# A change to a kernel

A Trainium2 kernel in Tile for eight cores. Each change is traced through the code before it is run; then its result is given, and at the end why.

## The inputs

From the reference program:

~~~python
kernel_name = 'mk_recurrent_d2_jaxref_r4_f5de78'
~~~

The reference program's inputs, by name, type and shape, before any split over the cores:

~~~text
L0_attn_x: bfloat16 [8, 512, 256]
L0_attn_w_qkv: bfloat16 [768, 256]
L0_attn_w_swiglu: bfloat16 [512, 256]
L0_attn_w_out: bfloat16 [256, 256]
L0_ffn_router_w1: bfloat16 [256, 128]
L0_ffn_router_w2: bfloat16 [128, 16]
L0_ffn_w1: bfloat16 [16, 256, 512]
L0_ffn_w2: bfloat16 [16, 256, 512]
L0_ffn_w3: bfloat16 [16, 512, 256]
L1_attn_ln_scale: bfloat16 [256]
L1_attn_ln_bias: bfloat16 [256]
L1_attn_wq: bfloat16 [256, 256]
L1_attn_wk: bfloat16 [256, 256]
L1_attn_wv: bfloat16 [256, 256]
L1_ffn_Wr: bfloat16 [256, 8]
L1_ffn_rb: bfloat16 [8]
L1_ffn_W1: bfloat16 [8, 256, 512]
L1_ffn_W2: bfloat16 [8, 512, 256]
L1_ffn_W3: bfloat16 [8, 256, 512]
L1_ffn_Ws1: bfloat16 [256, 512]
L1_ffn_Ws2: bfloat16 [512, 256]
L1_ffn_Ws3: bfloat16 [256, 512]
~~~

## The kernel

This version passes the check below. Parts that the changes do not touch are left out, as marked.

~~~python
import contextlib
import concourse.bass as bass
import concourse.tile as tile
from concourse import mybir
from concourse.libnrt import PhysicalAddress, logical_to_physical_core_id
from concourse.masks import make_identity
from concourse.replica_groups import get_dma_mask_from_physical
BF = mybir.dt.bfloat16
F32 = mybir.dt.float32
I32 = mybir.dt.int32
A = mybir.AluOpType
AF = mybir.ActivationFunctionType
AX = mybir.AxisListType
P = 128
def input_shard_spec():
    return {"L0_attn_x": (("core_a", "core_b", "hbm"), None, None)}
WHY = "counts, indices masked to 3 bits and a flag cannot leave their ranges"
class LazyWts:
    def __init__(self, lst, r):
        self.lst, self.r = lst, r
    def __getitem__(self, j):
        return self.lst[self.r][j]
def rev(ap, n):
    pat = [list(s) for s in ap.ap]
    return bass.AP(ap.tensor, ap.offset + (n - 1), [pat[0], [-1, n]])
def kernel(tc, ins, outs):
    nc = tc.nc
    V, S, T, G, SP = nc.vector, nc.scalar, nc.tensor, nc.gpsimd, nc.sync
    out = outs[0]
    ins = {k: v[:] for k, v in ins.items()}
    with tc.sbuf_pool(name="const", bufs=1) as cp, tc.sbuf_pool(name="work", bufs=1) as wp, tc.sbuf_pool(name="we", bufs=8) as wep:
        cur_pool = [wp]
        def W(shape, dt, name):
            return cur_pool[0].tile(shape, dt, name=name, tag=name)
# ... lines 35 to 40 left out
        wq_r = cp.tile([P, 6, 256], BF, name="wq_r")
        SP.dma_start(out=wq_r[:], in_=ins["L0_attn_w_qkv"].rearrange("(j p) d -> p j d", p=P))
        rw1 = cp.tile([P, 2, 128], BF, name="rw1")
        SP.dma_start(out=rw1[:], in_=ins["L0_ffn_router_w1"].rearrange("(k p) f -> p k f", p=P))
        rw2 = cp.tile([P, 32], BF, name="rw2")
        V.memset(rw2[:], 0.0)
        SP.dma_start(out=rw2[:, 0:16], in_=ins["L0_ffn_router_w2"])
        wsg_r = cp.tile([P, 4, 256], BF, name="wsg_r")
        SP.dma_start(out=wsg_r[:], in_=ins["L0_attn_w_swiglu"].rearrange("(j p) d -> p j d", p=P))
        wo_r = cp.tile([P, 2, 256], BF, name="wo_r")
        SP.dma_start(out=wo_r[:], in_=ins["L0_attn_w_out"].rearrange("(j p) d -> p j d", p=P))
        ew = []
        def load_pair(s1_, s2_, s3_):
            ts = []
            for nm, s_, pat in (("w1s", s1_, 0), ("w2s", s2_, 0), ("w3s", s3_, 1)):
                n = s_.shape[0]
                t_ = wep.tile([P, 2, 1024], BF, name=nm, tag=nm)
                if pat == 0:
                    v_ = t_[:, 0:n].rearrange("p e (k f) -> p e k f", k=2)
                else:
                    v_ = t_[:, 0:n].rearrange("p e (k f) -> p e k f", k=4)
                SP.dma_start(out=v_, in_=s_.rearrange("e (k p) f -> p e k f", p=P))
                ts.append(v_)
            return ts
# ... lines 65 to 67 left out
        wqk = cp.tile([P, 2, 2, 256], BF, name="wqk")
        SP.dma_start(out=wqk[:, 0], in_=ins["L1_attn_wq"].rearrange("(k p) e -> p k e", p=P))
        SP.dma_start(out=wqk[:, 1], in_=ins["L1_attn_wk"].rearrange("(k p) e -> p k e", p=P))
        wv = cp.tile([P, 2, 256], BF, name="wv")
        SP.dma_start(out=wv[:], in_=ins["L1_attn_wv"].rearrange("(k p) e -> p k e", p=P))
        lnT = cp.tile([P, 2, 2], BF, name="lnT")
# ... lines 74 to 76 left out
        lnTf = cp.tile([P, 2, 2], F32, name="lnTf")
        G.tensor_copy(lnTf[:], lnT[:])
        lnb = cp.tile([P, 2, 256], BF, name="lnb")
        SP.dma_start(out=lnb[:, 0], in_=ins["L1_attn_ln_scale"].partition_broadcast(P))
        SP.dma_start(out=lnb[:, 1], in_=ins["L1_attn_ln_bias"].partition_broadcast(P))
        rbb = cp.tile([P, 8], BF, name="rbb")
        SP.dma_start(out=rbb[:], in_=ins["L1_ffn_rb"].partition_broadcast(P))
        wr = cp.tile([P, 2, 8], BF, name="wr")
# ... lines 85 to 88 left out
        ident = cp.tile([P, P], BF, name="ident")
        make_identity(nc, ident[:])
        ones = cp.tile([P, P], BF, name="ones")
        V.memset(ones[:], 1.0)
        tri = cp.tile([P, P], BF, name="tri")
# ... lines 94 to 96 left out
        iota1 = cp.tile([P, 1, 64], BF, name="iota1")
        G.iota(iota1[:, 0, :], pattern=[[1, 64]], base=1, channel_multiplier=0, allow_small_or_imprecise_dtypes=True)
        S.preload_act_table_set("natural_log_exp_and_others")
        cst = cp.tile([P, 4], F32, name="cst")
        V.memset(cst[:, 0:1], 1e-6)
        V.memset(cst[:, 1:2], 1.1920929e-07)
        V.memset(cst[:, 2:3], 1.0)
        hmask = cp.tile([P, 8], F32, name="hmask")
        V.tensor_reduce(hmask[:], ident[:].rearrange("p (h d) -> p h d", d=16), AX.X, A.add)
        emask = cp.tile([P, 2], F32, name="emask")
        V.tensor_reduce(emask[:], hmask[:].rearrange("p (j t) -> p t j", t=2), AX.X, A.add)
        rev7 = cp.tile([1, 8], F32, name="rev7")
        G.iota(rev7[:], pattern=[[-1, 8]], base=7, channel_multiplier=0, allow_small_or_imprecise_dtypes=True)
        mhalf = cp.tile([P, 16], F32, name="mhalf")
        V.memset(mhalf[:], -0.5)
        V.memset(mhalf[:, 12:16], 0.125)
        def rsq(o, i):
            G.tensor_tensor(out=o, in0=i, in1=mhalf[:, 0 : i.shape[-1]], op=A.pow)
        def ln_stats(src, name):
            st = W([P, 4, 6], F32, name + "st")
            mv = W([P, 4, 2], F32, name + "mv")
            for i in range(4):
                V.bn_stats(out=st[:, i], in_=src[:, i])
                V.bn_aggr(out=mv[:, i], in_=st[:, i])
            return mv
        with tc.psum_pool(name="ps0", bufs=8) as pp, tc.sbuf_pool(name="work0", bufs=1) as wp0, tc.sbuf_pool(
            name="rot0", bufs=2
        ) as rp:
            cur_pool[0] = wp0
            def PS(shape, dt=F32):
                return pp.tile(shape, dt, name="ps", tag="ps")
            with tc.manual_schedule(engines={mybir.EngineType.Activation, mybir.EngineType.PE}):
                EPS = 1.1920929e-07
                mv = ln_stats(xt, "l0")
                vv = W([P, 8], F32, "vv")
                V.tensor_scalar(vv[:, 0:4], mv[:, :, 1], 1e-5, None, A.add)
                V.tensor_scalar(vv[:, 4:8], mv[:, :, 1], 1.0 + EPS, EPS * 1e-5, A.mult, A.add)
                rr = W([P, 8], F32, "rr")
                lrr = W([P, 8], F32, "lrr")
                S.activation(lrr[:], vv[:], AF.Ln)
                S.activation(rr[:], lrr[:], AF.Exp, scale=-0.5)
                S.preload_act_table_set("exp_and_others")
                xn = W([P, 4, 256], BF, "xn")
                for i in range(4):
                    V.tensor_scalar(xn[:, i], xt[:, i], mv[:, i, 0:1], rr[:, i : i + 1], A.subtract, A.mult)
                wqT = cp.tile([P, 2, 768], BF, name="wqT")
                wsgT = cp.tile([P, 2, 512], BF, name="wsgT")
                woT = cp.tile([P, 2, 256], BF, name="woT")
                for k in range(2):
                    t = PS([P, 6, 128], BF)
                    for j in range(6):
                        T.transpose(t[:, j], wq_r[:, j, k * 128 : k * 128 + 128], ident[:])
                    S.copy(wqT[:, k], t[:].rearrange("p j c -> p (j c)"))
                xnT = W([P, 2, 512], BF, "xnT")
                t = PS([P, 2, 4, 128], BF)
                for i in range(4):
                    for k in range(2):
# ... lines 154 to 156 left out
                for k in range(2):
                    for j in range(4):
                        T.transpose(t[:, k, j], wsg_r[:, j, k * 128 : k * 128 + 128], ident[:])
                V.tensor_copy(wsgT[:].rearrange("p k c -> p (k c)"), t[:].rearrange("p k j c -> p (k j c)"))
                hp = PS([P, 512])
                for k in range(2):
                    T.matmul(hp[:], rw1[:, k], xnT[:, k], start=k == 0, stop=k == 1)
                hth = W([P, 512], BF, "hth")
                S.activation(hth[:], hp[:], AF.Tanh, scale=0.5)
                S.preload_act_table_set("natural_log_exp_and_others")
                hs = W([P, 512], BF, "hs")
                V.scalar_tensor_tensor(hs[:], hth[:], 1.0, hp[:], A.add, A.mult)
                lg = PS([64, 256])
                def logits():
                    t = PS([P, 2, 2, 128], BF)
                    for k in range(2):
                        for j in range(2):
                            T.transpose(t[:, k, j], wo_r[:, j, k * 128 : k * 128 + 128], ident[:])
                    V.tensor_copy(woT[:].rearrange("p k c -> p (k c)"), t[:].rearrange("p k j c -> p (k j c)"))
                    for h in range(2):
                        T.matmul(lg[32 * h : 32 * h + 32], rw2[:], hs[:, h * 256 : h * 256 + 256], start=True, stop=True)
# ... lines 178 to 187 left out
                ncc = W([P, 4, 2], F32, "ncc")
                G.tensor_scalar(ncc[:, :, 0], cc[:], -1.0, None, A.mult)
                G.tensor_copy(ncc[:, :, 1], cc[:])
                G.tensor_tensor(c2[:], ncc[:], ncc[:], A.mult)
                G.tensor_scalar(c2[:], c2[:], 1.0 / 256, None, A.mult)
                junk = W([P, 256], BF, "junk")
                qks = []
                for ii in range(2):
                    vps = PS([P, 2, 256])
                    s2 = slice(2 * ii, 2 * ii + 2)
                    for h in range(2):
                        i = 2 * ii + h
                        qk = PS([P, 2, 256])
                        qks.append(qk)
                        for k in range(2):
                            T.matmul(
                                qk[:].rearrange("p a c -> p (a c)"),
                                xnT[:, k, i * 128 : i * 128 + 128],
                                wqT[:, k, 0:512],
                                start=k == 0,
                                stop=k == 1,
# ... lines 209 to 233 left out
                def cumsum(i):
                    c = PS([P, 2, 256])
                    cs.append(c)
                    for j in range(i):
                        T.matmul(c[:].rearrange("p a c -> p (a c)"), ones[:], wkv[:, j], start=j == 0, stop=False)
                    T.matmul(c[:].rearrange("p a c -> p (a c)"), tri[:], wkv[:, i], start=i == 0, stop=True)
# ... lines 240 to 269 left out
                def denom(i):
                    den = rp.tile([P, 256], F32, name="den", tag="den", bufs=4)
                    S.activation(den[:], cs[i][:, 0], AF.Ln, bias=cst[:, 0:1])
                    kvs = rp.tile([P, 256], BF, name="kvs", tag="kvs", bufs=4)
                    S.copy(kvs[:], cs[i][:, 1])
                    G.tensor_tensor(den[:], den[:], lnq[:, i], A.add)
                    dens.append((den, kvs))
                def gated(i):
                    den, kvs = dens[i]
                    y1 = rp.tile([P, 256], BF, name="y1", tag="y1")
                    S.activation(y1[:], den[:], AF.Exp, scale=-1.0)
                    G.tensor_tensor(yy[:, i], kvs[:], y1[:], A.mult)
# ... lines 282 to 312 left out
                def selh(hf):
                    for i in range(4):
                        V.tensor_tensor(
                            Sel[:, i, 8 * hf : 8 * hf + 8],
                            iota1[:].to_broadcast([P, 8, 64]),
                            posm[:, i, 8 * hf : 8 * hf + 8].unsqueeze(2).to_broadcast([P, 8, 64]),
                            A.is_equal,
                        )
# ... lines 321 to 347 left out
                ST = W([P, 8, 4, 128], BF, "ST")
                def STH(hf):
                    ts = [PS([P, 2, 4, 128], BF) for _ in range(2)]
                    for i in range(4):
                        for q in range(4):
                            T.transpose(
                                ts[q // 2][:, q % 2, i],
                                Sel[:, i, 8 * hf + 2 * q : 8 * hf + 2 * q + 2].rearrange("p e j -> p (e j)"),
                                ident[:],
                            )
                    for a in range(2):
                        V.tensor_copy(ST[:, 4 * hf + 2 * a : 4 * hf + 2 * a + 2], ts[a][:])
# ... lines 360 to 376 left out
                def GU(q):
# ... lines 378 to 392 left out
                    sg = rp.tile([P, 2, 4, 64], BF, name="sg0", tag="sg0")
                    S.activation(sg[:], g[:], AF.Silu)
                    hh = rp.tile([P, 2, 4, 64], BF, name="hh0", tag="hh0")
# ... lines 396 to 410 left out
                def CB(q):
                    for i in range(4):
                        T.matmul(
                            cmb[i // 2][:, i % 2],
                            ST[:, q, i],
                            Yw[:, q],
                            start=q == 0 and i % 2 == 0,
                            stop=q == 7 and i % 2 == 1,
                        )
# ... lines 420 to 439 left out
                for fb in range(2):
# ... lines 441 to 446 left out
                    th = rp.tile([P, 512], BF, name="th5", tag="th5")
# ... lines 448 to 474 left out
                x1 = wp.tile([P, 4, 256], F32, name="x1")
                sx = wp.tile([P, 4], F32, name="sx")
                sq = wp.tile([P, 4], F32, name="sq")
                for ii in range(2):
                    th = rp.tile([P, 2, 256], BF, name="th6", tag="th6")
                    S.activation(th[:], cmb[ii][:], AF.Silu)
                    b = rp.tile([P, 2, 256], BF, name="b6", tag="b6")
# ... lines 482 to 491 left out
                V.scalar_tensor_tensor(
                    junk3[:], x1[:, 3], 1.0, x1[:, 3], A.mult, A.mult, accum_out=sq[:, 3:4]
                )
        with tc.sbuf_pool(name="work1", bufs=1) as wp1, tc.sbuf_pool(
            name="rot1", bufs=2
        ) as rp, contextlib.ExitStack() as es:
            cur_pool[0] = wp1
            every = [wep.tile([P, 2, 1024], BF, name=nm, tag=nm) for nm in ("w1s", "w2s") * 2]
            cc_ = es.enter_context(
                tc.collective(replica_groups=[list(range(8))], shared_outs=[e[:] for e in every], sems=14)
            )
            xn1 = W([P, 4, 256], BF, "xn1")
            zn = W([P, 4, 256], BF, "zn")
            xn2 = W([P, 4, 256], BF, "xn2")
            x1T = W([P, 2, 512], BF, "x1T")
            x2T = W([P, 2, 512], BF, "x2T")
# ... lines 508 to 511 left out
            wsel = W([P, 4, 8], F32, "wsel")
            yacc = W([P, 4, 256], F32, "yacc")
            att = W([P, 4, 256], BF, "att")
            flgi = W([1, 32], I32, "flgi")
            G.memset(va[:], 1.0)
            with tc.psum_pool(name="psc", bufs=2) as pc, tc.psum_pool(name="psf", bufs=4) as pf:
                def PF(shape, dt=F32):
                    return pf.tile(shape, dt, name="pf", tag="pf")
                def expert(wts, chunks, fac, silu=False, late=0):
                    hT = rp.tile([P, 4, 512], BF, name="hT1", tag="hT1")
                    gs = {}
                    def gate(fb):
                        g = PF([P, 512])
                        for k in range(2):
                            T.matmul(g[:], wts[1][:, k, fb * 128 : fb * 128 + 128], x1T[:, k], start=k == 0, stop=k == 1)
                        th = rp.tile([P, 512], BF, name="th7", tag="th5")
                        if silu:
                            S.activation(th[:], g[:], AF.Silu)
                            a = th
                        else:
                            S.activation(th[:], g[:], AF.Tanh, scale=0.5)
                            if fb < late:
                                a = (th, g)
                            else:
                                a = rp.tile([P, 512], BF, name="a7", tag="a5")
                                V.scalar_tensor_tensor(a[:], th[:], 1.0, g[:], A.add, A.mult)
                        gs[fb] = a
                    def up(fb):
                        u = PF([P, 512])
                        for k in range(2):
                            T.matmul(u[:], wts[0][:, k, fb * 128 : fb * 128 + 128], x1T[:, k], start=k == 0, stop=k == 1)
                        if isinstance(gs[fb], tuple):
                            th, g = gs[fb]
                            gu = rp.tile([P, 512], BF, name="gu", tag="a5")
                            V.tensor_tensor(gu[:], g[:], u[:], A.mult)
                            G.scalar_tensor_tensor(hT[:, fb], th[:], 1.0, gu[:], A.add, A.mult)
                        else:
                            V.tensor_tensor(hT[:, fb], gs[fb][:], u[:], A.mult)
                    def down(i):
                        y = PF([P, 256])
                        for fb in range(4):
                            T.matmul(y[:], hT[:, fb, i * 128 : i * 128 + 128], wts[2][:, fb], start=fb == 0, stop=fb == 3)
                        if fac is None:
                            V.tensor_scalar(yacc[:, i], y[:], 0.5, None, A.mult)
                        else:
                            V.scalar_tensor_tensor(yacc[:, i], y[:], fac(i), yacc[:, i], A.mult, A.add)
                    for fb in range(4):
                        chunks.append((0.53, lambda fb=fb: gate(fb)))
                        chunks.append((0.53, lambda fb=fb: up(fb)))
                    for i in range(4):
                        chunks.append((0.53, lambda i=i: down(i)))
                def max_attention():
                    with tc.For_i(0, 16, 1) as hh:
                        qh = rp.tile([16, 2, 512], BF, name="qh", tag="qh", bufs=1)
                        for a in range(2):
                            ps = PF([16, 512])
                            for k in range(2):
                                T.matmul(
                                    ps[:], wqk[:, a, k, bass.ds(hh * 16, 16)], x2T[:, k], start=k == 0, stop=k == 1
                                )
                            V.tensor_copy(qh[:, a], ps[:])
                        for i in range(4):
                            ps = PF([P, 512])
                            T.matmul(ps[:], qh[:, 0, i * 128 : i * 128 + 128], qh[:, 1], start=True, stop=True)
                            nm = rp.tile([P, 4], F32, name="nm", tag="nm", bufs=1)
                            V.tensor_reduce(nm[:, 0:1], ps[:], AX.X, A.max)
                            V.tensor_scalar(nm[:, 1:2], nm[:, 0:1], -1.0 / 16, None, A.mult)
                            pr = rp.tile([P, 512], BF, name="pr", tag="pr", bufs=1)
                            S.activation(
                                pr[:], ps[:], AF.Exp, bias=nm[:, 1:2], scale=1.0 / 16, accum_out=nm[:, 2:3]
                            )
                            V.reciprocal(nm[:, 3:4], nm[:, 2:3])
                            t = PF([P, 4, 128], BF)
                            for kt in range(4):
                                T.transpose(t[:, kt], pr[:, kt * 128 : kt * 128 + 128], ident[:])
                            pt = rp.tile([P, 4, 128], BF, name="pt", tag="pt", bufs=1)
                            V.tensor_copy(pt[:], t[:])
                            o = PF([P, 16])
                            for kt in range(4):
                                T.matmul(
                                    o[:],
                                    pt[:, kt],
                                    va[:, kt, bass.ds(hh, 1), 0:16].rearrange("p h d -> p (h d)"),
                                    start=kt == 0,
                                    stop=kt == 3,
                                )
                            V.tensor_scalar(att[:, i, bass.ds(hh * 16, 16)], o[:], nm[:, 3:4], None, A.mult)
                mean1 = W([P, 4], F32, "mean1")
                V.tensor_scalar(mean1[:], sx[:], 1.0 / 256, None, A.mult)
                var1 = W([P, 4], F32, "var1")
                V.tensor_tensor(var1[:], mean1[:], mean1[:], A.mult)
                V.scalar_tensor_tensor(var1[:], sq[:], 1.0 / 256, var1[:], A.mult, A.subtract)
                V.tensor_scalar(var1[:], var1[:], 0.0, None, A.max)
                vv1 = W([P, 8], F32, "vv1")
                V.tensor_scalar(vv1[:, 0:4], var1[:], 1e-5, None, A.add)
                V.tensor_scalar(vv1[:, 4:8], var1[:], 1.0 + 1e-6, 1e-11, A.mult, A.add)
                rr1 = W([P, 8], F32, "rr1")
                lr1 = W([P, 8], F32, "lr1")
                with tc.manual_schedule(engines={mybir.EngineType.Activation, mybir.EngineType.PE}):
                    S.activation(lr1[:], vv1[:], AF.Ln)
                    S.activation(rr1[:], lr1[:], AF.Exp, scale=-0.5)
                    nb = W([P, 4], F32, "nb")
                    V.scalar_tensor_tensor(nb[:], mean1[:], -1.0, rr1[:, 4:8], A.mult, A.mult)
                    for i in range(4):
                        if i < 3:
                            V.tensor_scalar(
                                zn[:, i], x1[:, i], mean1[:, i : i + 1], rr1[:, 4 + i : 5 + i], A.subtract, A.mult
                            )
                        else:
                            S.activation(
                                zn[:, i], x1[:, i], AF.Identity, bias=nb[:, i : i + 1], scale=rr1[:, 4 + i : 5 + i]
                            )
                    for h in range(2):
                        tz = [PF([P, 2, 128], BF) for _ in range(2)]
                        for a in range(2):
                            for k in range(2):
                                T.transpose(tz[k][:, a], zn[:, 2 * h + a, k * 128 : k * 128 + 128], ident[:])
                        V.tensor_scalar(
                            x2T[:, 0, 256 * h : 256 * h + 256],
# ... lines 631 to 636 left out
                        S.activation(
# ... lines 638 to 640 left out
                            bias=lnTf[:, 1, 1:2],
                            scale=lnTf[:, 0, 1:2],
                        )
                    S.preload_act_table_set("exp_and_others")
                    V.tensor_scalar(xn1[:, 3], x1[:, 3], mean1[:, 3:4], rr1[:, 3:4], A.subtract, A.mult)
                    def proj(g):
                        if g:
                            pk, pq = PF([P, 512]), PF([P, 512])
                            for ps, a in ((pk, 1), (pq, 0)):
                                for k in range(2):
                                    T.matmul(
                                        ps[:], wqk[:, a, k, g * 128 : g * 128 + 128], x2T[:, k], start=k == 0, stop=k == 1
                                    )
                            V.tensor_copy(kT[:, g], pk[:])
                            for a in range(2):
                                V.tensor_scalar(qm[:, g, a], pq[:], emask[:, a : a + 1], None, A.mult)
                            return
                        hs_ = [slice(0, 256), slice(256, 512)]
                        pks, pqs = [], []
                        for h in hs_:
                            pqs.append(PF([P, 256]))
                            pks.append(PF([P, 256]))
                            for ps, a in ((pqs[-1], 0), (pks[-1], 1)):
                                for k in range(2):
                                    T.matmul(ps[:], wqk[:, a, k, 0:128], x2T[:, k, h], start=k == 0, stop=k == 1)
                            V.tensor_scalar(qm[:, 0, 0, h], pqs[-1][:], emask[:, 0:1], None, A.mult)
                            if h.start == 0:
                                V.tensor_copy(kT[:, 0, h], pks[0][:])
                        V.tensor_copy(kT[:, 0, hs_[1]], pks[1][:])
                        for h, pq in zip(hs_, pqs):
                            V.tensor_scalar(qm[:, 0, 1, h], pq[:], emask[:, 1:2], None, A.mult)
                    proj(0)
                    for i in range(3):
                        G.tensor_scalar(xn1[:, i], x1[:, i], mean1[:, i : i + 1], rr1[:, i : i + 1], A.subtract, A.mult)
                    pts = {}
                    def step(g, kt):
                        pts[g, kt] = rp.tile([P, 4, 512], BF, name="pts", tag="pts", bufs=6)
                        sc = [pc.tile([P, 2, 512], F32, name="sc", tag="sc") for _ in range(2)]
                        for h in range(4):
                            T.matmul(
                                sc[h // 2][:, h % 2],
                                kT[32 * h : 32 * h + 32, g // 2, kt * 128 : kt * 128 + 128],
                                qm[32 * h : 32 * h + 32, g // 2, g % 2],
                                start=True,
                                stop=True,
                                tile_position=(32 * h, 0),
                            )
                        for a in range(2):
                            S.activation(pts[g, kt][:, 2 * a : 2 * a + 2], sc[a][:], AF.Exp, scale=1.0 / 16)
                    def pv(g):
                        oT = PF([P, 512])
                        for kt in range(4):
                            for h in range(4):
                                T.matmul(
                                    oT[32 * h : 32 * h + 32],
                                    va[:, kt, 8 * (g // 2) + 2 * h + g % 2],
                                    pts[g, kt][:, h],
                                    start=kt == 0,
                                    stop=kt == 3,
                                    tile_position=(0, 32 * h),
                                )
                        os_ = rp.tile([P, 512], BF, name="os", tag="os")
                        V.tensor_copy(os_[:], oT[:])
                        return os_
                    def pv2(g, os_):
                        t = PF([P, 4, 4, 32], BF)
                        for i in range(4):
                            T.transpose(
                                t[:, i].rearrange("p h d -> p (h d)"), os_[:, i * 128 : i * 128 + 128], ident[:]
                            )
                        rd = rp.tile([P, 4, 4, 1], F32, name="rd", tag="rd")
                        V.reciprocal(rd[:], t[:, :, :, 16:17])
                        V.tensor_tensor(
                            att[:].rearrange("p q (b a t d) -> p q b a t d", b=2, a=4, t=2)[:, :, g // 2, :, g % 2],
                            t[:, :, :, 0:16],
                            rd[:].to_broadcast([P, 4, 4, 16]),
                            A.mult,
                        )
                    steps = [(g, kt) for g in range(4) for kt in range(4)]
                    step(*steps[0])
                    def vproj(ii):
                        ps = PF([P, 2, 16, 16])
                        for h in range(2):
                            i = 2 * ii + h
                            for k in range(2):
                                T.matmul(
                                    ps[:, h].rearrange("p h d -> p (h d)"),
                                    x2T[:, k, i * 128 : i * 128 + 128],
                                    wv[:, k],
                                    start=k == 0,
                                    stop=k == 1,
                                )
                        V.tensor_copy(va[:, 2 * ii : 2 * ii + 2, :, 0:16], ps[:])
                    tx = [PF([P, 4, 128], BF) for _ in range(2)]
                    for i in range(4):
                        for k in range(2):
                            T.transpose(tx[k][:, i], xn1[:, i, k * 128 : k * 128 + 128], ident[:])
                    for k in range(2):
                        V.tensor_copy(x1T[:, k], tx[k][:].rearrange("p i c -> p (i c)"))
# ... lines 740 to 746 left out
                    raw = W([P, 4, 8], F32, "raw")
                    V.tensor_scalar(raw[:], lp[:], 1.0 / 16, None, A.mult)
                    V.tensor_tensor(sel[:], raw[:], rbb[:].unsqueeze(1).to_broadcast([P, 4, 8]), A.add)
                    v8 = W([P, 4, 8], F32, "v8")
# ... lines 751 to 757 left out
                    def extremes():
                        tt = lambda o, a, b, op: G.tensor_tensor(o, a, b, op)
                        for a in range(2):
                            x, y = ext
                            if a:
                                tt(x[:], kT[:], kT[:], A.mult)
                            else:
                                tt(y[:], qm[:, :, 0], qm[:, :, 1], A.add)
                                tt(x[:], y[:], y[:], A.mult)
                            for n in (256, 128):
                                tt(y[:, :, 0:n], x[:, :, 0:n], x[:, :, n : 2 * n], A.add)
                                tt(x[:, :, 0:n], y[:, :, 0:n], y[:, :, 0:n], A.mult)
                            tt(x[:, :, 0:64], x[:, :, 0:64], x[:, :, 64:128], A.add)
                            tt(fin[:, 2 * a : 2 * a + 2], x[:, :, 0:32], x[:, :, 32:64], A.add)
                        for n in (16, 8, 4, 2, 1):
                            tt(fin[:, :, 0:n], fin[:, :, 0:n], fin[:, :, n : 2 * n], A.add)
                        tt(pw[:], fin[:, :, 0], mhalf[:, 12:16], A.pow)
                        tt(pw[:, 2:4], pw[:, 0:2], pw[:, 2:4], A.mult)
                    def guard():
                        qkm = pw[:, 2:4]
                        bnd = PF([1, 2, 8])
                        for g in range(2):
                            T.matmul(bnd[:, g], qkm[:, g : g + 1], hmask[:], start=True, stop=True)
                        bm = W([1, 2], F32, "bm")
                        V.tensor_reduce(bm[:, 0:1], bnd[:].rearrange("p g h -> p (g h)"), AX.X, A.max)
                        V.tensor_scalar(bm[:, 0:1], bm[:, 0:1], 60.0 * 16, -1.0, A.is_le, A.mult)
                        V.tensor_scalar(bm[:, 1:2], bm[:, 0:1], 1.0, None, A.add)
                        V.tensor_copy(flgi[:, 16:17], bm[:, 1:2])
                        V.scalar_tensor_tensor(
                            bm[:, 0:1], bm[:, 1:2], 1024.0, R["key8"][:, 2:3], A.mult, A.max
                        )
                        V.tensor_scalar(bm[:, 1:2], R["key8"][:, 4:5], 7.5, 1024.0, A.is_gt, A.mult)
                        V.tensor_tensor(bm[:, 0:1], bm[:, 0:1], bm[:, 1:2], A.max)
                        V.tensor_copy(flgi[:, 17:18], bm[:, 0:1])
                    rk = []
                    pos1 = W([P, 4, 8], F32, "pos1")
                    pr = W([P, 4, 2], F32, "pr")
                    Sl = W([P, 4, 2, 64], BF, "Sl")
                    Slw = W([P, 4, 2, 64], BF, "Slw")
                    SlT = W([P, 4, 128], BF, "SlT")
                    xg = W([P, 2, 128], BF, "xg")
                    def pick(rs):
                        for r in rs:
                            V.tensor_scalar(
                                wsel[:, :, r : r + 1],
                                w8[:, :, bass.ds(R["idx"][r], 1)],
                                1.0 if r < 4 else 2.0,
                                None,
                                A.mult,
                            )
                    def slots():
                        for a in range(2):
                            V.tensor_copy(pr[:, :, a : a + 1], pos1[:, :, bass.ds(R["idx"][2 + a], 1)])
                        V.tensor_tensor(
                            Sl[:],
                            iota1[:].unsqueeze(1).to_broadcast([P, 4, 2, 64]),
                            pr[:].unsqueeze(3).to_broadcast([P, 4, 2, 64]),
                            A.is_equal,
                        )
                        G.tensor_tensor(Slw[:], Sl[:], wsel[:, :, 2:4].unsqueeze(3).to_broadcast([P, 4, 2, 64]), A.mult)
                    def gather():
                        g = PF([P, 2, 128])
                        for k in range(2):
                            for i in range(4):
                                T.matmul(
                                    g[:, k],
                                    xn1[:, i, k * 128 : k * 128 + 128],
                                    Sl[:, i].rearrange("p a c -> p (a c)"),
                                    start=i == 0,
# ... lines 827 to 833 left out
                    C = {}
                    def cup(which):
                        u = PF([P, 4, 2, 64])
                        for a in range(2):
                            for fb in range(4):
                                for k in range(2):
                                    T.matmul(
                                        u[:, fb, a],
                                        rk[2 + a][which][:, k, fb * 128 : fb * 128 + 128],
                                        xg[:, k, 64 * a : 64 * a + 64],
                                        start=k == 0,
                                        stop=k == 1,
                                    )
                        if which:
                            th = rp.tile([P, 4, 2, 64], BF, name="th7", tag="th5")
                            S.activation(th[:], u[:], AF.Tanh, scale=0.5)
                            C["a"] = rp.tile([P, 4, 2, 64], BF, name="a7", tag="a5")
                            V.scalar_tensor_tensor(C["a"][:], th[:], 1.0, u[:], A.add, A.mult)
                        else:
                            C["h"] = W([P, 4, 2, 64], BF, "ch")
                            V.tensor_tensor(C["h"][:], C["a"][:], u[:], A.mult)
                    def cdown():
                        y = PF([P, 256])
                        for fb in range(4):
# ... lines 858 to 866 left out
                        V.tensor_copy(C["y"][:], y[:])
                    def scatter(ii):
                        o = PF([P, 2, 256])
                        for h in range(2):
                            T.matmul(o[:, h], SlT[:, 2 * ii + h], C["y"][:], start=True, stop=True)
                        sl = slice(2 * ii, 2 * ii + 2)
                        V.tensor_tensor(yacc[:, sl], o[:], yacc[:, sl], A.add)
                    R = {}
                    def load_experts(es_):
                        ts = [wep.tile([P, 2, 1024], BF, name=nm, tag=nm) for nm in ("w1s", "w2s", "w3s")]
                        res = []
                        for a, e in enumerate(es_):
# ... lines 879 to 886 left out
                            res.append(vs_)
                        return res
                    def routing():
                        cnt = PF([1, 32])
                        posp = PF([P, 4, 8])
                        T.matmul(cnt[:], ones[:, 0:1], mk1[:].rearrange("p i e -> p (i e)"), start=True, stop=True)
                        for i in range(4):
                            for j in range(i + 1):
                                T.matmul(
                                    posp[:, i], (tri if j == i else ones)[:], mk1[:, j], start=j == 0, stop=j == i
                                )
                        V.tensor_tensor(pos1[:], posp[:], mk1[:], A.mult)
# ... lines 899 to 911 left out
                    def weights():
# ... lines 913 to 918 left out
                        p8 = W([P, 4, 8], F32, "p8")
                        S.activation(p8[:], tt[:], AF.Exp)
                        sm1 = W([P, 4], F32, "sm1")
                        V.tensor_reduce(sm1[:], p8[:], AX.X, A.add)
                        V.reciprocal(sm1[:], sm1[:])
                        V.tensor_scalar(sm1[:], sm1[:], 0.5, None, A.mult)
                        V.tensor_tensor(w8[:], p8[:], sm1[:].unsqueeze(2).to_broadcast([P, 4, 8]), A.mult)
                        pick(range(4))
                        slots()
                    ex = [[], [], []]
                    expert([w_[:, 0] for w_ in sw], ex[0], None)
                    for r in range(2):
                        expert(LazyWts(rk, r), ex[r + 1], lambda i, r=r: wsel[:, i, r : r + 1])
                    fills = ex[0][:8] + ex[1][:2] + ex[0][8:] + ex[1][2:8]
                    fills += [(0.7, gather)] + ex[2][:4] + [(0.53, lambda: cup(1)), (0.53, lambda: cup(0))]
                    fills += ex[2][4:8] + ex[1][8:] + [(0.6, cdown)] + ex[2][8:10] + [(0.27, lambda: scatter(0))]
                    fills += ex[2][10:] + [(0.27, lambda: scatter(1))]
                    fills.insert(1, (0.2, routing))
                    fills.insert(5, (0.1, weights))
                    fills.insert(9, (1.06, lambda: proj(1)))
                    osd = {}
                    total = sum(c for c, _ in fills) + 3 * 1.5
                    for i in range(4):
                        G.tensor_tensor(xn2[:, i], zn[:, i], lnb[:, 0], A.mult)
                        G.tensor_tensor(xn2[:, i], xn2[:, i], lnb[:, 1], A.add)
                    spent, done = 0.0, 0
                    vproj(1)
                    for n, s_ in enumerate(steps):
                        if n < 2:
                            continue
                        step(*s_)
                        if n == 15:
                            guard()
                        g, kt = s_
                        if g > 0 and kt == 1:
                            osd[g - 1] = pv(g - 1)
                            spent += 1.2
                        if g > 0 and kt == 2:
                            pv2(g - 1, osd[g - 1])
                            spent += 0.3
                        while done < len(fills) and (n == 15 or spent + fills[done][0] / 2 < total * (n - 1) / 13.5):
                            fills[done][1]()
                            spent += fills[done][0]
                            done += 1
                        if n == 5:
                            extremes()
                    pv2(3, pv(3))
                    S.preload_act_table_set("silu_and_others")
                    _, keys = nc.values_load_multi_w_load_instructions(
                        flgi[:, 0:8], min_val=0, max_val=8191, skip_runtime_bounds_check_because=WHY
                    )
                    _, flags = nc.values_load_multi_w_load_instructions(
                        flgi[:, 16:18], min_val=0, max_val=8191, skip_runtime_bounds_check_because=WHY
                    )
                s1 = W([P, 4, 256], BF, "zn")
                def residual():
                    for ii in range(2):
                        sl = slice(2 * ii, 2 * ii + 2)
                        V.tensor_tensor(s1[:, sl], att[:, sl], xn2[:, sl], A.add)
                residual()
                def run_expert(wts, fac):
                    fl = []
                    expert(wts, fl, fac, silu=True)
                    for _, f in fl:
                        f()
                def overflow(r):
                    ov = rp.tile([P, 4], F32, name="ov", tag="ov")
                    V.tensor_scalar(ov[:], pr[:, :, r - 2], 64.0, 2.0, A.is_gt, A.mult)
                    V.tensor_tensor(wsel[:, :, r], wsel[:, :, r], ov[:], A.mult)
                    run_expert(rk[r], lambda i: wsel[:, i, r : r + 1])
                with tc.If(flags[1] > 8 * 64 + 7):
                    with tc.If(keys[2] > 8 * 64 + 7):
                        overflow(2)
                        with tc.If(keys[3] > 8 * 64 + 7):
                            overflow(3)
                    with tc.If(keys[4] > 7):
                        pick(range(4, 8))
                        for r in (4, 6):
                            for a, wts in enumerate(load_experts(R["idx"][r : r + 2])):
                                run_expert(wts, lambda i, r=r + a: wsel[:, i, r : r + 1])
                    with tc.If(flags[0] > 0):
                        max_attention()
                        residual()
                        S.preload_act_table_set("silu_and_others")
            mine = W([P, 4, 256], BF, "xn1")
            for ii in range(2):
                sl = slice(2 * ii, 2 * ii + 2)
                th = rp.tile([P, 2, 256], BF, name="th8", tag="th6")
                S.activation(th[:], yacc[:, sl], AF.Silu)
                b = rp.tile([P, 2, 256], BF, name="b8", tag="b6")
                V.tensor_tensor(b[:], th[:], s1[:, sl], A.mult)
                V.tensor_tensor(mine[:, sl], b[:], x1[:, sl], A.add)
            slot = lambda r, ii: every[r // 2][:, r % 2, 512 * ii : 512 * ii + 512]
            def store(r, ii, ap):
                (S if r % 2 else SP).dma_start(
                    out=out[r, 256 * ii : 256 * ii + 256].rearrange("(i p) d -> p i d", p=P),
                    in_=ap.rearrange("p (i d) -> p i d", i=2),
                )
            mine_f = [mine[:, 2 * ii : 2 * ii + 2].rearrange("p i d -> p (i d)") for ii in range(2)]
            for arm in tc.SwitchCoreId(
                [mybir.EngineType.Pool, mybir.EngineType.SP, mybir.EngineType.Activation], n=512
            ):
                r = arm.logical % 8
                phys = lambda k: logical_to_physical_core_id(arm.logical - r + k, arm.node_id_4)
                if r:
                    pa = PhysicalAddress.from_phys(phys(0), node_id=arm.node_id_4)
                    for ii in range(2):
# ... lines 1026 to 1032 left out
                        )
                else:
                    cc_.wait_entry_barrier(synchronizes=[e[:] for e in every])
                    for ii in range(2):
# ... lines 1037 to 1042 left out
~~~

## The check

Each version is built for the chip and then run in the instruction-level simulator with its race detector on. The run must end, and the outputs must be finite and agree with the reference within bounds. A version can fail by a data race, a semaphore race, a deadlock, NaN or inf, wrong values, a read of memory that it has not written, or a refusal by the build. The simulator fills memory that was never written with NaN and refuses most reads of bytes that still belong to an earlier tile. Tile gives a tile its slot at its first write; tiles of one tag take their slots in the order in which the code first writes them, while other ready work may be reordered; a deadlock over slots is found when the kernel is built.

## Change 1, to the kernel above

~~~diff
--- before.py
+++ after.py
@@ -139,9 +139,9 @@
                 xn = W([P, 4, 256], BF, "xn")
                 for i in range(4):
                     V.tensor_scalar(xn[:, i], xt[:, i], mv[:, i, 0:1], rr[:, i : i + 1], A.subtract, A.mult)
-                wqT = cp.tile([P, 2, 768], BF, name="wqT")
-                wsgT = cp.tile([P, 2, 512], BF, name="wsgT")
-                woT = cp.tile([P, 2, 256], BF, name="woT")
+                wqT = W([P, 2, 768], BF, "wqT")
+                wsgT = W([P, 2, 512], BF, "wsgT")
+                woT = W([P, 2, 256], BF, "woT")
                 for k in range(2):
                     t = PS([P, 6, 128], BF)
                     for j in range(6):
@@ -552,7 +552,7 @@
                         for fb in range(4):
                             T.matmul(y[:], hT[:, fb, i * 128 : i * 128 + 128], wts[2][:, fb], start=fb == 0, stop=fb == 3)
                         if fac is None:
-                            V.tensor_scalar(yacc[:, i], y[:], 0.5, None, A.mult)
+                            V.tensor_scalar(yacc[:, i], y[:], 0.25, None, A.mult)
                         else:
                             V.scalar_tensor_tensor(yacc[:, i], y[:], fac(i), yacc[:, i], A.mult, A.add)
                     for fb in range(4):
@@ -576,7 +576,7 @@
                             nm = rp.tile([P, 4], F32, name="nm", tag="nm", bufs=1)
                             V.tensor_reduce(nm[:, 0:1], ps[:], AX.X, A.max)
                             V.tensor_scalar(nm[:, 1:2], nm[:, 0:1], -1.0 / 16, None, A.mult)
-                            pr = rp.tile([P, 512], BF, name="pr", tag="pr", bufs=1)
+                            pr = rp.tile([P, 512], BF, name="pr", tag="th5")
                             S.activation(
                                 pr[:], ps[:], AF.Exp, bias=nm[:, 1:2], scale=1.0 / 16, accum_out=nm[:, 2:3]
                             )
@@ -584,7 +584,7 @@
                             t = PF([P, 4, 128], BF)
                             for kt in range(4):
                                 T.transpose(t[:, kt], pr[:, kt * 128 : kt * 128 + 128], ident[:])
-                            pt = rp.tile([P, 4, 128], BF, name="pt", tag="pt", bufs=1)
+                            pt = rp.tile([P, 4, 128], BF, name="pt", tag="a5")
                             V.tensor_copy(pt[:], t[:])
                             o = PF([P, 16])
                             for kt in range(4):
@@ -702,6 +702,8 @@
                         os_ = rp.tile([P, 512], BF, name="os", tag="os")
                         V.tensor_copy(os_[:], oT[:])
                         return os_
+                    def gcols(t, g):
+                        return t[:].rearrange("p q (b a t d) -> p q b a t d", b=2, a=4, t=2)[:, :, g // 2, :, g % 2]
                     def pv2(g, os_):
                         t = PF([P, 4, 4, 32], BF)
                         for i in range(4):
@@ -711,11 +713,13 @@
                         rd = rp.tile([P, 4, 4, 1], F32, name="rd", tag="rd")
                         V.reciprocal(rd[:], t[:, :, :, 16:17])
                         V.tensor_tensor(
-                            att[:].rearrange("p q (b a t d) -> p q b a t d", b=2, a=4, t=2)[:, :, g // 2, :, g % 2],
+                            gcols(att, g),
                             t[:, :, :, 0:16],
                             rd[:].to_broadcast([P, 4, 4, 16]),
                             A.mult,
                         )
+                        if g < 3:
+                            G.tensor_tensor(gcols(s1, g), gcols(att, g), gcols(xn2, g), A.add)
                     steps = [(g, kt) for g in range(4) for kt in range(4)]
                     step(*steps[0])
                     def vproj(ii):
@@ -801,7 +805,7 @@
                             V.tensor_scalar(
                                 wsel[:, :, r : r + 1],
                                 w8[:, :, bass.ds(R["idx"][r], 1)],
-                                1.0 if r < 4 else 2.0,
+                                0.5 if r < 4 else 1.0,
                                 None,
                                 A.mult,
                             )
@@ -925,14 +929,32 @@
                         V.tensor_tensor(w8[:], p8[:], sm1[:].unsqueeze(2).to_broadcast([P, 4, 8]), A.mult)
                         pick(range(4))
                         slots()
+                    s1 = W([P, 4, 256], BF, "s1")
+                    sb = W([P, 4, 256], BF, "sb")
+                    c3 = W([P, 4, 4, 16], F32, "c3")
+                    mine = W([P, 4, 256], BF, "mine")
+                    def prep(ii):
+                        sl = slice(2 * ii, 2 * ii + 2)
+                        th = rp.tile([P, 2, 256], BF, name="th8", tag="th6")
+                        S.activation(th[:], yacc[:, sl], AF.Tanh)
+                        V.scalar_tensor_tensor(sb[:, sl], th[:], 1.0, yacc[:, sl], A.add, A.mult)
+                        b = rp.tile([P, 2, 256], BF, name="b8", tag="b6")
+                        V.tensor_tensor(b[:], sb[:, sl], s1[:, sl], A.mult)
+                        V.tensor_tensor(mine[:, sl], b[:], x1[:, sl], A.add)
+                        V.tensor_tensor(
+                            c3[:, sl],
+                            b[:].rearrange("p q (b a t d) -> p q b a t d", b=2, a=4, t=2)[:, :, 1, :, 1],
+                            gcols(x1, 3)[:, sl],
+                            A.add,
+                        )
                     ex = [[], [], []]
                     expert([w_[:, 0] for w_ in sw], ex[0], None)
                     for r in range(2):
                         expert(LazyWts(rk, r), ex[r + 1], lambda i, r=r: wsel[:, i, r : r + 1])
                     fills = ex[0][:8] + ex[1][:2] + ex[0][8:] + ex[1][2:8]
                     fills += [(0.7, gather)] + ex[2][:4] + [(0.53, lambda: cup(1)), (0.53, lambda: cup(0))]
-                    fills += ex[2][4:8] + ex[1][8:] + [(0.6, cdown)] + ex[2][8:10] + [(0.27, lambda: scatter(0))]
-                    fills += ex[2][10:] + [(0.27, lambda: scatter(1))]
+                    fills += ex[2][4:8] + ex[1][8:] + [(0.6, cdown)] + ex[2][8:10] + [(0.27, lambda: scatter(0)), (0.0, lambda: prep(0))]
+                    fills += ex[2][10:] + [(0.27, lambda: scatter(1)), (0.0, lambda: prep(1))]
                     fills.insert(1, (0.2, routing))
                     fills.insert(5, (0.1, weights))
                     fills.insert(9, (1.06, lambda: proj(1)))
@@ -942,12 +964,13 @@
                         G.tensor_tensor(xn2[:, i], zn[:, i], lnb[:, 0], A.mult)
                         G.tensor_tensor(xn2[:, i], xn2[:, i], lnb[:, 1], A.add)
                     spent, done = 0.0, 0
+                    G.tensor_copy(gcols(s1, 3), gcols(xn2, 3))
                     vproj(1)
                     for n, s_ in enumerate(steps):
                         if n < 2:
                             continue
                         step(*s_)
-                        if n == 15:
+                        if n == 13:
                             guard()
                         g, kt = s_
                         if g > 0 and kt == 1:
@@ -956,26 +979,22 @@
                         if g > 0 and kt == 2:
                             pv2(g - 1, osd[g - 1])
                             spent += 0.3
-                        while done < len(fills) and (n == 15 or spent + fills[done][0] / 2 < total * (n - 1) / 13.5):
+                        while done < len(fills) and (n == 15 or spent + fills[done][0] / 2 < total * (n - 1) / 12.5):
                             fills[done][1]()
                             spent += fills[done][0]
                             done += 1
                         if n == 5:
                             extremes()
                     pv2(3, pv(3))
-                    S.preload_act_table_set("silu_and_others")
+                    m3 = W([P, 4, 4, 16], BF, "m3")
+                    V.tensor_tensor(m3[:], gcols(att, 3), gcols(sb, 3), A.mult)
+                    V.tensor_tensor(gcols(mine, 3), m3[:], c3[:], A.add)
                     _, keys = nc.values_load_multi_w_load_instructions(
                         flgi[:, 0:8], min_val=0, max_val=8191, skip_runtime_bounds_check_because=WHY
                     )
                     _, flags = nc.values_load_multi_w_load_instructions(
                         flgi[:, 16:18], min_val=0, max_val=8191, skip_runtime_bounds_check_because=WHY
                     )
-                s1 = W([P, 4, 256], BF, "zn")
-                def residual():
-                    for ii in range(2):
-                        sl = slice(2 * ii, 2 * ii + 2)
-                        V.tensor_tensor(s1[:, sl], att[:, sl], xn2[:, sl], A.add)
-                residual()
                 def run_expert(wts, fac):
                     fl = []
                     expert(wts, fl, fac, silu=True)
@@ -987,6 +1006,7 @@
                     V.tensor_tensor(wsel[:, :, r], wsel[:, :, r], ov[:], A.mult)
                     run_expert(rk[r], lambda i: wsel[:, i, r : r + 1])
                 with tc.If(flags[1] > 8 * 64 + 7):
+                    S.preload_act_table_set("silu_and_others")
                     with tc.If(keys[2] > 8 * 64 + 7):
                         overflow(2)
                         with tc.If(keys[3] > 8 * 64 + 7):
@@ -998,16 +1018,15 @@
                                 run_expert(wts, lambda i, r=r + a: wsel[:, i, r : r + 1])
                     with tc.If(flags[0] > 0):
                         max_attention()
-                        residual()
                         S.preload_act_table_set("silu_and_others")
-            mine = W([P, 4, 256], BF, "xn1")
-            for ii in range(2):
-                sl = slice(2 * ii, 2 * ii + 2)
-                th = rp.tile([P, 2, 256], BF, name="th8", tag="th6")
-                S.activation(th[:], yacc[:, sl], AF.Silu)
-                b = rp.tile([P, 2, 256], BF, name="b8", tag="b6")
-                V.tensor_tensor(b[:], th[:], s1[:, sl], A.mult)
-                V.tensor_tensor(mine[:, sl], b[:], x1[:, sl], A.add)
+                    for ii in range(2):
+                        sl = slice(2 * ii, 2 * ii + 2)
+                        V.tensor_tensor(s1[:, sl], att[:, sl], xn2[:, sl], A.add)
+                        th = rp.tile([P, 2, 256], BF, name="th8", tag="th6")
+                        S.activation(th[:], yacc[:, sl], AF.Silu, scale=2.0)
+                        b = rp.tile([P, 2, 256], BF, name="b8", tag="b6")
+                        V.tensor_tensor(b[:], th[:], s1[:, sl], A.mult)
+                        V.tensor_tensor(mine[:, sl], b[:], x1[:, sl], A.add)
             slot = lambda r, ii: every[r // 2][:, r % 2, 512 * ii : 512 * ii + 512]
             def store(r, ii, ap):
                 (S if r % 2 else SP).dma_start(
~~~

### Trace

1. Inventory of the diff, in order.
- `wqT`, `wsgT`, `woT` move from `cp` to `W`, so to `wp0` while `cur_pool[0] = wp0`.
- The shared expert's factor goes 0.5 to 0.25; `pick` goes 1.0/2.0 to 0.5/1.0.
- `max_attention`: `pr` takes tag `th5`, `pt` takes tag `a5`.
- `gcols` is new; `pv2` adds a GpSimd add into `s1` for g < 3.
- New tiles in work1: `s1`, `sb`, `c3`, `mine`, `m3`. New function `prep`, entered twice in `fills` at cost 0.0.
- A GpSimd copy seeds `gcols(s1, 3)` with `xn2`.
- `guard` moves from n == 15 to n == 13; the pacing divisor goes 13.5 to 12.5.
- The tail: `residual` and the final Silu loop are removed, `m3` is added, and the slow path recomputes inside the outer `If`.

2. Moved weights. `wqT` is read by the layer 0 matmul `wqT[:, k, 0:512]`, and `woT` and `wsgT` are filled from `wo_r` and `wsg_r`. The printed layer 1 code uses `wqk`, `wv` and `wts`, none of these three. Leaving `wp0` therefore takes nothing that printed layer 1 code reads.

3. Is the halving consistent? Before, the result used silu(Y). Now yacc = Y/2, and `th = tanh(yacc)`, `sb = (th + 1) * yacc` gives Y/2 · (1 + tanh(Y/2)) = silu(Y). The compact path takes its weight from `Slw`, made with `wsel[:, :, 2:4]`, which is halved. `overflow` multiplies the halved `wsel` by 2.0, and `pick(range(4, 8))` gives 1.0, both half of before. The slow path applies `AF.Silu, scale=2.0`. All terms agree (cdown is partly left out).

4. Tags in `max_attention`. `pr` is [P, 512] BF, the same 1024 bytes as `th7` on `th5`; `pt` is [P, 4, 128] BF, the same as `a7`. Each is allocated, used and finished within one `i`, and no live `th7` or `a7` spans the call. No size grows.

5. Activation tables. Tanh in `prep` runs under `exp_and_others`, which the Trainium skill's ScalarE page lists as holding tanh as well as exp. Silu now follows a preload inside the `If`.

6. `guard` at n = 13. It needs `pw` from `extremes()` at n == 5, and `R["key8"]`, presumably from `routing` (partly left out), which is fill 1. `extremes` reads `kT[:]` and `qm` for both g, so `proj(1)` must come first. It is fill 9. Its predecessors cost 0.2 + 0.1 + 7·0.53 = 4.01, and pv(0) at n = 5 adds 1.2, giving at most 5.21. The n = 5 limit is about 8.9, so `proj(1)` has been issued by then. That closes.

7. New operands. `G.tensor_tensor(gcols(s1, g), gcols(att, g), gcols(xn2, g), A.add)` has only SBUF operands, so GpSimd's lack of a PSUM port does not matter. `c3` and `m3` are [P, 4, 4, 16], matching `gcols` with free dims q, a, d. `sb` is read for group 3 after `prep`, which wrote it whole.

8. Who writes `s1` before `prep` reads it? `prep(ii)` reads `s1[:, sl]`, all 256 columns. Group 3 (b=1, t=1) comes from the copy before the loop. Groups 0, 1 and 2 come only from `pv2(0)`, `pv2(1)`, `pv2(2)`. The call is under `if g > 0 and kt == 2: pv2(g - 1, ...)`, so they fall at n = 6, 10 and 14. The question is whether pacing ever issues `prep(0)` before n = 14, since its 0.0 cost gives no barrier of its own.

9. Costs. Three experts give 36 chunks at 0.53: 19.08. gather 0.7, two cups 1.06, cdown 0.6, two scatters 0.54, routing 0.2, weights 0.1, proj 1.06. The sum is 23.34, and `total` = 23.34 + 4.5 = 27.84. After `prep(0)` in the list remain `ex[2][10:]` (1.06), scatter(1) (0.27) and prep(1) (0). So the fills before `prep(0)` cost 23.34 − 1.33 = 22.01.

10. Trip n = 2: the limit is 27.84·1/12.5 = 2.23, only a few chunks. Trip n = 12: the limit is 27.84·11/12.5 = 24.50; pv(0), pv2(0), pv(1), pv2(1) have added 3.0. Reaching `prep(0)` would need spent = 25.01, so it is not issued yet.

11. Trip n = 13, g = 3, kt = 1: `osd[2] = pv(2)` adds 1.2, so attention has added 4.2. The limit is 27.84·12/12.5 = 26.73. scatter(0) is tested at 22.01 − 0.27 + 4.2 = 25.94, plus 0.135 = 26.08, below the limit, so it runs. `prep(0)` is tested at 26.21 + 0 < 26.73: it runs too. down(2) is tested at 26.475 and runs; down(3) at 27.0 stops the loop.

12. So `prep(0)` is written at n = 13, before `pv2(2)` at n = 14. Under the old divisor the limit would have been 24.75 and it would have stayed back. `V.tensor_tensor(b[:], sb[:, sl], s1[:, sl], A.mult)` for q = 0, 1 reads the group 2 columns (b=1, t=0), 64 per q, that nothing has written. Tile tracks dependencies from the order in which the code writes accesses, so the later GpSimd add is ordered after this read, never before it.

13. Could another write cover those bytes? `s1` is a fresh tile with its own tag; its only earlier writes are gcols 3, 0 and 1. The bytes are either never-written NaN or leftovers of an earlier tile in that space. `prep(1)` comes at n = 14 or 15, after `pv2(2)`, and is sound. The `If` recompute runs later and only on overflow.

14. The remaining tail: `m3` and `mine` group 3 follow `prep` and `pv2(3, ...)`, and `xn2` and `x1` are still live. The slow path rewrites `s1` and `mine` whole, with attention complete.

15. Weighing: one fault, certain on every schedule because build-time arithmetic fixes it. The forecast is a read of unwritten `s1` columns in `prep(0)`, met before any NaN could reach `mine` and the output.

Verdict before the run: it reads memory that it has not written, or goes out of bounds (chance of passing: 4 in 100).

### Result

The version read memory that it had not written, or went out of bounds.

~~~text
concourse.bass_interp.WorkerFailure: Worker process crashed during simulation: 1 (exit code 1), 2 (exit code 1), 3 (exit code 1), 4 (exit code 1), 5 (exit code 1), 6 (exit code 1), 7 (exit code 1), 8 (exit code 1)
Worker 1 raised RuntimeError: Attempt to read data for sbuf tensor s1_1249 (id: 178) accessed memory that's potentially conflicting with
- xeT_493 (line 34, id: 105)
(The other workers' errors are in this exception's `raised`, and on stderr.)
~~~

## Trying a fix

Steps 11 and 12 found it: `prep(0)`, issued at n = 13, reads group 2 columns of `s1` (`s1_1249`, id 178) before `pv2(2)` writes them; those bytes still belong to `xeT_493` (id 105). The repair must hold both `prep` entries, the only zero-cost ones, until n = 14.

~~~diff
--- before.py
+++ after.py
@@ -980,5 +980,7 @@
                             pv2(g - 1, osd[g - 1])
                             spent += 0.3
-                        while done < len(fills) and (n == 15 or spent + fills[done][0] / 2 < total * (n - 1) / 12.5):
+                        while done < len(fills) and (n >= 14 or fills[done][0] > 0) and (
+                            n == 15 or spent + fills[done][0] / 2 < total * (n - 1) / 12.5
+                        ):
                             fills[done][1]()
                             spent += fills[done][0]
~~~

At n = 13 the loop stops behind `scatter(0)`. At n = 14 `pv2(2)` is written first, so groups 0 to 3 of `s1` are all in place, and the limit of 28.95 admits every remaining fill. No tile or count is added; two `down` chunks may only move one trip later. A numeric or ordering fault in the new tail, which the stopped run never reached, is the remaining risk and looks small. Chance of passing: 88 in 100.

The patched version passed the check.

The pass bears out that both `prep` fills may run once `pv2(2)` has written group 2; it cures the fault, though the patched version was not run on a chip. The forecast's "two `down` chunks may only move one trip later" overcounts: `down(2)` alone leaves n = 13, since `down(3)`, tested at 27.0, stopped there already. `prep(0)`'s place at n = 13 is given up. A later change that gives `prep` a cost must also move this gate.

## Why change 1 failed

The rule, from the check's statement and the message: a read may not touch bytes that no write to its tile has filled; the simulator refuses most such reads where the bytes still belong to an earlier tile, as here, and fills memory that was never written with NaN. Before the change `residual()` wrote `s1` whole, after the loop and after `pv2(3, pv(3))`, and the final loop read it only then, so no pacing figure could put a read ahead of a write.

A chip would be harmed too: by the code, stale bytes enter `mine` for group 2 in q = 0 and 1, and the tail rewrites only group 3 unless the outer `If` runs (not run on a chip).

The trace in hindsight. The forecast was right, and by the true cause. Steps 8 and 11 decided it, and both hold. One remark is too narrow: step 13 says that the `If` recompute runs "only on overflow", but `guard` also raises `flags[1]` to 1024 when its bound on the scores fails or `R["key8"][:, 4:5]` exceeds 7.5. The verdict does not rest on it, since that recompute comes after the faulty read in any case. Step 13 left open "never-written NaN or leftovers"; the message settles it as leftovers. Step 6 rested on a guess that `R["key8"]` comes from `routing`, and step 3 on the partly left-out `cdown`; the patched version, which alters neither, shows no fault there in the simulator.

To carry over. When work is put into a cost-paced fill list and reads a buffer that fixed loop trips write in parts, compute the trip at which pacing issues it and compare that with the trip of the last write it needs.
